# A change to a kernel

A Trainium2 kernel in raw Bass for eight cores. Each change is traced through the code before it is run; then its result is given, and at the end why.

## The inputs

From the reference program:

~~~python
kernel_name = 'mk_sandwich_d1_jaxref_1024_5518d8'
def setup_inputs(seed: int = 0):
    np.random.seed(seed)
    _w = jnp.asarray
    def _L0_attn_setup():
        import jax, jax.numpy as jnp
        from jax import lax
        import numpy as np
        D_MODEL = 1024
        D_STATE = 16
        D_CONV = 4
        EXPAND = 2
        D_INNER = EXPAND * D_MODEL
        B, L = (2, 2048)
        key = jax.random.key(seed)
        ks = jax.random.split(key, 8)
        s = 0.02
        x = jax.random.normal(ks[0], (B, L, D_MODEL), dtype=jnp.float32)
        in_proj_w = jax.random.normal(ks[1], (D_MODEL, 2 * D_INNER), dtype=jnp.float32) * s
        conv_w = jax.random.normal(ks[2], (D_INNER, 1, D_CONV), dtype=jnp.float32) * 0.2
        conv_b = jax.random.normal(ks[3], (D_INNER,), dtype=jnp.float32) * 0.02
        x_proj_w = jax.random.normal(ks[4], (D_INNER, 2 * D_STATE + 1), dtype=jnp.float32) * s
        dt_w = jax.random.normal(ks[5], (D_INNER,), dtype=jnp.float32) * 0.1
        dt_b = jnp.full((D_INNER,), -2.0, dtype=jnp.float32)
        A_log = jnp.log(jnp.broadcast_to(jnp.arange(1, D_STATE + 1, dtype=jnp.float32), (D_INNER, D_STATE)))
        Dp = jnp.ones((D_INNER,), dtype=jnp.float32)
        out_proj_w = jax.random.normal(ks[6], (D_INNER, D_MODEL), dtype=jnp.float32) * s
        return {'x': x, 'in_proj_w': in_proj_w, 'conv_w': conv_w, 'conv_b': conv_b, 'x_proj_w': x_proj_w, 'dt_w': dt_w, 'dt_b': dt_b, 'A_log': A_log, 'D': Dp, 'out_proj_w': out_proj_w}
    _L0_attn_in = _L0_attn_setup()
    def _L0_ffn_setup():
        import jax, jax.numpy as jnp
        import numpy as np
        B, L, D = (2, 2048, 1024)
        E = 15
        H = D * 1
        K = 3
        T = 1.0
        key = jax.random.key(seed)
        ks = jax.random.split(key, 12)
        s = 0.02
        return {'x': jax.random.normal(ks[0], (B, L, D), dtype=jnp.float32), 'router_W': jax.random.normal(ks[1], (D, E), dtype=jnp.float32) * s, 'router_b': jnp.zeros((E,), dtype=jnp.float32), 'sW1': jax.random.normal(ks[2], (D, H), dtype=jnp.float32) * s, 'sb1': jnp.zeros((H,), dtype=jnp.float32), 'sW2': jax.random.normal(ks[3], (H, D), dtype=jnp.float32) * s, 'sb2': jnp.zeros((D,), dtype=jnp.float32), 'eW1': jax.random.normal(ks[4], (E, D, H), dtype=jnp.float32) * s, 'eb1': jnp.zeros((E, H), dtype=jnp.float32), 'eW2': jax.random.normal(ks[5], (E, H, D), dtype=jnp.float32) * s, 'eb2': jnp.zeros((E, D), dtype=jnp.float32)}
    _L0_ffn_in = _L0_ffn_setup()
    _d = {
        "L0_attn_x": _L0_attn_in["x"],
        "L0_attn_in_proj_w": _L0_attn_in["in_proj_w"],
        "L0_attn_conv_w": _L0_attn_in["conv_w"],
        "L0_attn_conv_b": _L0_attn_in["conv_b"],
        "L0_attn_x_proj_w": _L0_attn_in["x_proj_w"],
        "L0_attn_dt_w": _L0_attn_in["dt_w"],
        "L0_attn_dt_b": _L0_attn_in["dt_b"],
        "L0_attn_A_log": _L0_attn_in["A_log"],
        "L0_attn_D": _L0_attn_in["D"],
        "L0_attn_out_proj_w": _L0_attn_in["out_proj_w"],
        "L0_ffn_router_W": _L0_ffn_in["router_W"],
        "L0_ffn_router_b": _L0_ffn_in["router_b"],
        "L0_ffn_sW1": _L0_ffn_in["sW1"],
        "L0_ffn_sb1": _L0_ffn_in["sb1"],
        "L0_ffn_sW2": _L0_ffn_in["sW2"],
        "L0_ffn_sb2": _L0_ffn_in["sb2"],
        "L0_ffn_eW1": _L0_ffn_in["eW1"],
        "L0_ffn_eb1": _L0_ffn_in["eb1"],
        "L0_ffn_eW2": _L0_ffn_in["eW2"],
        "L0_ffn_eb2": _L0_ffn_in["eb2"],
    }
    _x0 = _d["L0_attn_x"]
    _d["L0_attn_x"] = jax.random.normal(jax.random.fold_in(jax.random.key(seed), 1), (8, 2048, 1024), dtype=_x0.dtype)
    del _x0
    return _d
~~~

## The kernel

This version passes the check below. Parts that the changes do not touch are left out, as marked.

~~~python
import contextlib
import numpy as np
import concourse.bass as bass
import concourse.mybir as mybir
from concourse.bass_utils import run_bass_kernel_spmd
F32 = mybir.dt.float32
F16 = mybir.dt.float16
BF16 = mybir.dt.bfloat16
I32 = mybir.dt.int32
U32 = mybir.dt.uint32
AL = mybir.AluOpType
ACT = mybir.ActivationFunctionType
AX = mybir.AxisListType
D = 1024
DI = 2048
L = 2048
# ... lines 17 to 19 left out
T = 512
NQ = L // T
NB = L // 128
EPS = 1e-5
XR = 20
# ... lines 25 to 30 left out
LAST = 256
KC = {}
NCW = 0
# ... lines 34 to 42 left out
    def put(self, engine, step, *task):
        engine.setdefault(step, []).append(task)
        self.end = max(self.end, step + 1)
class Unit:
    def __init__(self, half, expert, part, buf, lead):
        self.half, self.expert, self.part, self.buf, self.lead = half, expert, part, buf, lead
        self.routed = expert < NE
        self.at = {}
def make_units():
    out, pieces = [], []
    def run(members, slots):
        first = len(out)
        for n, (half, expert, part, buf) in enumerate(members):
            out.append(Unit(half, expert, part, buf, n > 0))
        todo = [("mT", first, a) for a in range(2) if out[first].routed]
        for i in range(first, len(out)):
            more = i + 1 < len(out) and out[i + 1].routed
            todo += [("w1", i, c) for c in range(4)]
            todo += [("mT", i + 1, 0)] if more else []
            todo += [("w2", i, 0, 0), ("w2", i, 0, 1)]
            todo += [("mT", i + 1, 1)] if more else []
            todo += [("w2", i, 1, 0), ("w2", i, 1, 1)]
        for t in todo:
            step = next(slots)
            out[t[1]].at[(t[0],) + t[2:]] = step
            pieces.append((step, t))
        return step + 1
    def each(start, *counts):
        n = 0
        while True:
            step = start + n
            for _ in range(counts[n % len(counts)] if step < LAST + 9 else 1):
# ... lines 75 to 83 stand in the diff
    s = run([(0, 12, 0, 1)], each(max(s, LAST + 9), 1))
    s = run([(1, 15, 2, 2)], each(s, 1))
    s = run([(1, 15, 3, 2), (0, 13, 0, 0), (0, 14, 0, 1)], each(s, 1))
    run([(1, e, 0, (0, 2, 1, 3)[e % 4]) for e in range(NE)], each(s, 1))
    return out, pieces
UNITS, PIECES = make_units()
END1 = PIECES[-1][0]
def before(i):
    for k in range(i - 1, -1, -1):
        if UNITS[k].buf == UNITS[i].buf:
# ... lines 94 to 97 left out
def shared(n):
    return [i for i, u in enumerate(UNITS) if not u.routed and 4 * u.half + u.part == n][0]
# ... lines 100 to 111 left out
def make_plan():
    p = Plan()
    for tb in range(4):
# ... lines 115 to 119 left out
    for g in range(NG + 1):
        if g < NG:
            p.put(p.pe, -1, "xin", 0, g)
            p.put(p.act, -1, "ev_xin", 0, g)
# ... lines 124 to 148 stand in the diff
                p.put(p.act, t + 2, "ev_logit", q - 1, tb)
        if q == NQ:
            for tb in range(4):
                t = o + 2 + 2 * tb
                for half in range(2):
                    p.put(p.pe, t - 1 + half, "op", q - 1, half, tb)
                    p.put(p.act, t + half, "ev_op", q - 1, half, tb)
                p.put(p.dve, t, "st2", q - 1, tb)
                p.put(p.act, t + 2, "norm2", q - 1, tb)
                p.put(p.dve, t + 1, "x2", q - 1, tb)
                f = UNITS[S14].at[("w1", 0)]
# ... lines 160 to 163 left out
                p.put(p.act, n + 2, "ev_logit", q - 1, tb)
            for tb in range(4):
# ... lines 166 to 195 stand in the diff
            b, c, d = (a + 3, a + 5, a + 6) if q == 2 else (a + 6, a + 8, a + 9)
            p.put(p.dve, a, "r_max", h)
# ... lines 198 to 217 left out
    for i, u in enumerate(UNITS):
        if loads(i) and early(i):
            k = before(i)
            for m in range(2):
                for piece in range(2):
                    at = 64 + 9 if k < 0 else UNITS[k].at[("w1", 2 * piece + 1) if m == 0 else ("w2", piece, 1)] + 1
# ... lines 224 to 251 left out
        self.xt, self.xl = [], []
        for tb in range(4):
# ... lines 254 to 273 left out
def build_program():
# ... lines 275 to 282 left out
    x_in = din("x", (L, D))
    w_in = din("w_in", (8, 128, 4096))
    w_out = din("w_out", (2, 2, 128, 4096))
    pk_c = din("pk_c", (128, NCW))
# ... lines 287 to 293 left out
    e_b2 = din("e_b2", (16, D))
# ... lines 295 to 300 left out
    scr_dt = dscr("scr_dt", (NQ, T), F32)
# ... lines 302 to 307 left out
    with st:
# ... lines 309 to 314 left out
        kc = sb("kc", (128, NCW))
# ... lines 316 to 342 left out
        ds = sb("ds", (128, 4 * T))
# ... lines 344 to 350 left out
        bch = sb("bch", (32, T), F16)
        xt = sb("xt", (128, 2, D))
        xl = sb("xl", (128, 2, D), BF16)
# ... lines 354 to 356 left out
        mv2 = sb("mv2", (128, 4, 8))
        mv3 = sb("mv3", (128, 2, 4))
# ... lines 359 to 399 left out
        bcd = dte
        bcs = xr[0:16, XR - 4:XR, :].rearrange("p a n -> p (a n)").bitcast(F32)
# ... lines 402 to 406 left out
        d_c, d_f, d_m = sem("d_c"), sem("d_f"), sem("d_m")
        d_xt, d_w, d_dg, d_dd = sems("d_xt", 2), sems("d_w", 2), sems("d_dg", 2), sems("d_dd", 2)
        d_ws, d_wf, d_wx, d_wxs = sems("d_ws", 2), sems("d_wf", 2), sems("d_wx", 4), sem("d_wxs")
        d_dgs = sems("d_dgs", 6)
        d_bcs, d_dtr = sem("d_bcs"), sem("d_dtr")
        d_br, d_cr = sems("d_br", 4), sems("d_cr", 4)
        d_wo, d_ce, d_wo3, d_b1, d_cw = sem("d_wo"), sems("d_ce", 2), sems("d_wo3", 2), sem("d_b1"), sem("d_cw")
# ... lines 414 to 421 left out
        v_x2, v_out, v_chain = sem("v_x2"), sem("v_out"), sem("v_chain")
# ... lines 423 to 426 left out
        a_chain, a_fev, a_tev, a_cev = sem("a_chain"), sem("a_fev"), sem("a_tev"), sem("a_cev")
        a_n1, a_n2, a_n3, a_n4 = sem("a_n1"), sem("a_n2"), sem("a_n3"), sem("a_n4")
        a_sx, a_sz = sem("a_sx"), sem("a_sz")
        a_dt, a_a, a_rex, a_relu, a_bc = sem("a_dt"), sem("a_a"), sem("a_rex"), sem("a_relu"), sem("a_bc")
# ... lines 431 to 435 left out
            return w[:, piece * 4096:(piece + 1) * 4096]
        def diag0(g):
# ... lines 438 to 447 stand in the diff
            if q < NQ - 1:
                return xgu[:, tb, :]
            return xlnT[:, 2 * tb:2 * tb + 2, :].rearrange("p a n -> p (a n)")
# ... lines 451 to 453 left out
        def xc(h, b):
            if h == 0:
                return ds[:, (b % 2) * D:(b % 2 + 1) * D]
# ... lines 457 to 463 left out
        def fbk(task):
            return FB[od.f[task] % 2]
        XT_IX = {key: n for n, key in enumerate(od.xt)}
        XL_IX = {key: n for n, key in enumerate(od.xl)}
# ... lines 468 to 478 left out
        def u_read(i):
            return 4 * min(3, UNITS[i].at[("mT", 0)] // 64)
        LOAD_IX, RT_IX, count, n_rt = {}, {}, {}, 0
        for i, u in enumerate(UNITS):
# ... lines 483 to 487 left out
        def e_done(i, m, piece):
            return (d_ep if early(i) else d_e[UNITS[i].buf])[2 * m + piece]
        LAST_F = max(n for task, n in od.f.items())
# ... lines 491 to 497 stand in the diff
                    else:
                        sy.wait_ge(d_x2s[n % 2], X2_VAL[od.xt[n - 2]])
                        if pk == "l2":
                            sy.wait_ge(a_n3, 4 * pa + pb + 1)
                blk = 4 * a + b
                src = x_in[blk * 128:(blk + 1) * 128, :]
                sy.dma_start(xt[:, n % 2, :], src).then_inc(d_xt[n % 2], 16)
# ... lines 505 to 520 left out
            def load_dg(n):
                q, g = n // 16 + 1, n % 16
                if n >= 2:
                    sy.wait_ge(p_f, od.f[("conv", (n - 2) // 16 + 1, (n - 2) % 16)] + 1)
                sy.wait_ge(d_dgs[g % 6], 16 * (g // 6 + 1))
                sy.dma_start(dg[:, n % 2, :], scr_dg[g][:, 0:512]).then_inc(d_dg[n % 2], 16)
            def load_dd(s_):
                if s_ >= 2:
                    sy.wait_ge(p_y, 4 * (s_ - 2) + 1)
                sy.wait_ge(d_dgs[s_ % 16 % 6], 16 * (s_ % 16 // 6 + 1))
# ... lines 531 to 539 stand in the diff
                sy.dma_start(dtr[:], scr_dt[q:q + 1, :].partition_broadcast(128)).then_inc(d_dtr, 16)
            def load_b(q, j):
                if q >= 1:
# ... lines 543 to 552 left out
            def store_x2(q, tb):
                n = XT_IX[("l2", q, tb)]
                sy.wait_ge(v_x2, 4 * q + tb + 1)
                blk = 4 * q + tb
                sy.dma_start(scr_x2[blk * 128:(blk + 1) * 128, :], xt[:, n % 2, :]).then_inc(d_x2s[n % 2], 16)
            def store_x3(q, tb):
                n = XL_IX[("l2", q, tb)]
                sy.wait_ge(a_n3, 4 * q + tb + 1)
                blk = 4 * (q % 2) + tb
                sy.dma_start(scr_x3[q // 2][blk * 128:(blk + 1) * 128, :], xl[:, n % 2, :]).then_inc(d_x3s[n % 2], 16)
            def load_o3(u):
# ... lines 564 to 567 left out
                sy.dma_start(w_o3[:, u, :], scr_out[1, u]).then_inc(d_wo3[u], 16)
            def load_e(i, m, piece):
# ... lines 570 to 579 left out
                else:
                    sy.wait_ge(p_y, LAST)
                    sy.wait_ge(p_f, od.f[("op", NQ - 1, 1, 3)] + 1)
# ... lines 583 to 592 left out
            def load_xc(h, b):
                for slot in range(2):
                    sy.wait_ge(d_x2s[slot], X2_VAL[last_of(od.xt, slot, 2 * h + 1)])
# ... lines 596 to 609 left out
            def load_cg(h, b):
# ... lines 611 to 615 left out
                done = 1 + max(i for i, u in enumerate(UNITS) if u.half == h)
# ... lines 617 to 620 left out
                sy.dma_start(cg(h, b), scr_y[h].rearrange("(t k) n -> t (k n)", k=4)[128 * b:128 * (b + 1), :]
                             ).then_inc(d_xc[b], 16)
            def store_out(h, b):
# ... lines 624 to 637 stand in the diff
                sy.dma_start(scr_dg[g], diag0(g)).then_inc(d_dgs[g % 6], 16)
                if g % 4 == 3:
                    sy.wait_ge(d_wx[g // 4], 16)
                    sy.dma_start(scr_in[g // 4], w_first[:, g // 4, :]).then_inc(d_wxs, 16)
            n_xt, n_unit, n_dg, n_dd = 4, 0, 0, 0
            while n_dd < 2:
                load_dd(n_dd)
                n_dd += 1
            store_bc(0)
# ... lines 647 to 653 stand in the diff
                sy.wait_ge(d_wf[n], 16)
                sy.dma_start(scr_in[od.units[n][2]], wr[:, n, :]).then_inc(d_ws[n], 16)
            n_unit = 2
            for step in range(0, plan.end):
                s_, j_ = step // 4, step % 4
                q_, r_ = step // 64, step % 64
                if step < LAST:
                    if j_ == 0:
                        while n_dd < min(64, s_ + 2):
                            load_dd(n_dd)
                            n_dd += 1
                while n_unit < len(od.units):
# ... lines 666 to 670 left out
                        sy.wait_ge(d_wf[n_unit % 2], 16 * (n_unit // 2 + 1))
                        sy.dma_start(scr_in[u[2]], wr[:, n_unit % 2, :]).then_inc(d_ws[n_unit % 2], 16)
# ... lines 673 to 682 stand in the diff
                if step < LAST - 4 and r_ >= 61:
                    load_c(q_ + 1, r_ - 61)
                if 1 <= q_ < NQ and r_ == 0:
                    load_c(q_, 3)
                if 1 <= q_ < NQ:
# ... lines 688 to 702 stand in the diff
                    load_o3(step > LAST - 32)
                if step in (LAST - 2, LAST - 1):
                    load_xt(n_xt)
                    n_xt += 1
                if step > LAST and step - LAST in (5, 7, 9, 11):
                    tb = (step - LAST - 5) // 2
                    store_x2(NQ - 1, tb)
                    if tb < 2:
                        load_xt(n_xt)
                        n_xt += 1
                    if tb < 2:
                        store_x3(NQ - 1, tb)
# ... lines 715 to 730 left out
        def pool_prog(g):
# ... lines 732 to 736 left out
            def gather(i, a):
# ... lines 738 to 741 left out
                g.wait_ge(v_x2, u_read(i))
                for slot in range(2):
                    g.wait_ge(d_x3s[slot], X3_VAL[last_of(od.xl, slot, 2 * x.half + 1)])
# ... lines 745 to 770 left out
            def store_y(i, rw):
                x = UNITS[i]
                g.wait_ge(a_cev, 4 * i + 2 + rw + 1)
                if x.routed:
                    g.indirect_dma_start(scr_y[x.half], bass.IndirectOffsetOnAxis(sinfo[:, x.half, 2 * x.expert + rw, 2:3], 0),
                                         ysc[:, rw, :], None, bounds_check=bound, oob_is_err=False
                                         ).then_inc(d_ys[rw], 16)
                else:
                    row = 256 * x.part + 128 * rw
                    g.dma_start(scr_y[x.half].rearrange("(t k) n -> t k n", k=4)[row:row + 128, 3, :],
# ... lines 781 to 790 stand in the diff
            n_cast, n_first = 0, 2
            for step in range(0, plan.end):
# ... lines 793 to 815 left out
        def dve_prog(v):
            cnt = [0]
            def chain(inst):
                inst.then_inc(v_chain, 1)
                cnt[0] += 1
                v.wait_ge(v_chain, cnt[0])
            def stats(src, mv, done):
                v.bn_stats(bst[:, 0, :], src[:, 0:512])
                chain(v.bn_stats(bst[:, 1, :], src[:, 512:1024]))
                chain(v.bn_aggr(mv[:, 0:2], bst[:]))
                v.tensor_scalar(mv[:, 2:3], mv[:, 0:1], -1.0, None, AL.mult).then_inc(done, 1)
            def st2(q, tb):
                v.wait_ge(a_fev, od.f[("op", q, 1, tb)] + 1)
                stats(usl(q, tb), mv2[:, tb, :], v_s2)
            def x2(q, tb):
# ... lines 831 to 836 stand in the diff
                    v.wait_ge(v_x2, n + 1)
                    if tb == 0:
                        v.wait_ge(a_n3, n - 1)
                    elif tb >= 2:
                        v.wait_ge(a_n3, n - 1)
                    stats(xt[:, x_n % 2, :], mv3[:, n % 2, :], v_s3)
            def st4(h, b):
# ... lines 844 to 847 left out
                chain(v.bn_stats(bst[:, 1, :], ps[1][:]))
                chain(v.bn_aggr(mv4[:, n % 2, 0:2], bst[:]))
                v.tensor_scalar(mv4[:, n % 2, 2:3], mv4[:, n % 2, 0:1], -1.0, None, AL.mult).then_inc(v_s4, 1)
            def fin(h, b):
                n = 8 * h + b
                v.wait_ge(a_n4, n + 1)
                for dh in range(2):
                    out = xc(h, b)[:, dh * 512:(dh + 1) * 512]
                    inst = v.scalar_tensor_tensor(out, banks(h, b)[dh][:], mv4[:, n % 2, 3:4], out, AL.mult, AL.add)
# ... lines 857 to 863 left out
            def r_top(h):
# ... lines 865 to 875 left out
                for k in range(3):
                    inst = v.tensor_tensor(oh[:, k], k_ioe.unsqueeze(1).broadcast_to((128, HB, NE)),
# ... lines 878 to 886 left out
            def r_slot(h):
# ... lines 888 to 891 left out
                chain(v.tensor_scalar(slm[:], rank, CAP - 0.5, 8192.0, AL.is_gt, AL.mult))
                chain(v.tensor_add(sls[:], rank, k_ios.unsqueeze(1).broadcast_to((128, HB, NE))))
                chain(v.tensor_max(slm[:], slm[:], sls[:]))
                for k in range(3):
                    chain(v.tensor_mul(sls[:], oh[:, k], slm[:]))
                    chain(v.reduce_sum(slf[:, k, :], sls[:], AX.X))
                v.tensor_tensor(sli[:, h], slf[:], k_over.rearrange("p (k b) -> p k b", k=3), AL.min)
# ... lines 899 to 901 left out
                chain(v.reduce_max(big[:, h:h + 1], rkc[0:1, 128:128 + NE], AX.X))
                if h == 1:
# ... lines 904 to 910 stand in the diff
                v.tensor_copy(info[:, :, :, 2], k_whr[:, 1]).then_inc(k_inf, 1)
                v.memset(av[:, :, :, 0:2], 0.0)
                v.memset(bv[:, :, :, 0:2], 0.0)
                for g in range(NG):
                    if g >= 6:
                        v.wait_ge(d_dgs[g % 6], 16 * (g // 6))
                        v.wait_ge(p_f, od.f[("conv", 0, g - 6)] + 1)
                    for k in range(4):
                        v.tensor_scalar(diag0(g)[:, k * 128:(k + 1) * 128], k_eyh, k_conv_w[:, g, k:k + 1], None, AL.mult)
                    v.tensor_scalar(diag0(g)[:, 512:640], k_eyh, k_d[:, g:g + 1], None, AL.mult).then_inc(k_dia, 1)
            def dbx(step):
                s_, j = step // 4, step % 4
                q, g = s_ // 16, s_ % 16
                if j == 0:
                    v.wait_ge(a_dt, s_ + 1)
                    v.wait_ge(a_sx, 4 * q + g // 4 + 1)
# ... lines 927 to 933 left out
            def scans(step):
# ... lines 935 to 939 left out
                v.tensor_tensor_scan(hv[:].rearrange("p n t -> p (n t)"),
                                     av[:, step % 2].rearrange("p n t -> p (n t)"),
                                     bv[:, step % 2].rearrange("p n t -> p (n t)"), 0.0,
                                     AL.mult, AL.add).then_inc(v_scan, 1)
# ... lines 944 to 984 left out
        def act_prog(s):
            cnt = [0]
            def chain(inst):
                inst.then_inc(a_chain, 1)
                cnt[0] += 1
                s.wait_ge(a_chain, cnt[0])
            def rstd(mv, scale=1.0):
                chain(s.activation(mv[:, 3:4], mv[:, 1:2], ACT.Ln, bias=EPS, scale=scale))
                chain(s.activation(mv[:, 3:4], mv[:, 3:4], ACT.Exp, scale=-0.5))
                chain(s.activation(mv[:, 2:3], mv[:, 3:4], ACT.Identity, scale=mv[:, 2:3]))
            def wait_f(task):
                s.wait_ge(p_f, od.f[task] + 1)
            def stats(src, mv, junk):
                chain(s.activation(junk, src, ACT.Identity, accum_out=mv[:, 0:1]))
                chain(s.activation(mv[:, 2:3], mv[:, 0:1], ACT.Identity, scale=-1.0 / D))
                chain(s.activation(junk, src, ACT.Square, bias=mv[:, 2:3], accum_out=mv[:, 1:2]))
                rstd(mv, 1.0 / D)
            def norm1(q, tb):
                n = 4 * q + tb
# ... lines 1004 to 1018 stand in the diff
                    if pk == "l1":
                        s.wait_ge(p_f, od.f[("lnT", pq, ptb)] + 1)
                    else:
                        s.wait_ge(p_f, od.f[("x3T", pq, ptb)] + 1)
                        s.wait_ge(d_x3s[l_n % 2], X3_VAL[od.xl[l_n - 2]])
            def norm2(q, tb):
                n = 4 * q + tb
                x_n = XT_IX[("l2", q, tb)]
                mv = mv2[:, tb, :]
# ... lines 1028 to 1045 stand in the diff
                x_n, l_n = XT_IX[("l2", q, tb)], XL_IX[("l2", q, tb)]
                mv = mv3[:, n % 2, :]
                s.wait_ge(v_x2, n + 1)
                wait_xl(l_n)
                if q == NQ - 1:
# ... lines 1051 to 1057 stand in the diff
                n = 8 * h + b
                mv = mv4[:, n % 2, :]
                s.wait_ge(v_s4, n + 1)
                rstd(mv)
                s.wait_ge(d_xc[b], 48 * h + 32)
                s.activation(xc(h, b), xc(h, b), ACT.Identity, bias=mv[:, 2:3]).then_inc(a_n4, 1)
            def ev_lnT(q, tb):
                wait_f(("lnT", q, tb))
                s.copy(xlnT[:, :, tb * 128:(tb + 1) * 128],
                       fbk(("lnT", q, tb))[:].bitcast(BF16).rearrange("p (k n) -> p k n", k=8)).then_inc(a_fev, 1)
            def ev_xin(q, g):
                n = 16 * q + g
                if n >= 2:
                    s.wait_ge(p_f, od.f[("conv", (n - 2) // 16, (n - 2) % 16)] + 1)
# ... lines 1072 to 1074 left out
                wait_f(("xin", q, g))
                s.copy(carry[:, g, 0:3], fbk(("xin", q, g))[:, T - 3:T])
                s.copy(upre[:, n % 2, 3:T + 3], fbk(("xin", q, g))[:]).then_inc(a_fev, 1)
            def ev_conv(q, g):
                wait_f(("conv", q, g))
# ... lines 1080 to 1083 left out
                s.activation(xr[:, xs(q, g), :], fbk(("conv", q, g))[:], ACT.Identity,
                             bias=k_conv_b[:, g:g + 1]).then_inc(a_fev, 1)
            def silux(q, b):
                s.wait_ge(a_fev, od.f[("conv", q, 4 * b + 3)] + 1)
                sl = xs(q, 4 * b)
                s.activation(xr[:, sl:sl + 4, :], xr[:, sl:sl + 4, :], ACT.Silu).then_inc(a_sx, 1)
            def ev_zin(q, g):
                wait_f(("zin", q, g))
# ... lines 1092 to 1094 left out
                s.copy(zr[:, xs(q, g), :], fbk(("zin", q, g))[:]).then_inc(a_fev, 1)
            def siluz(q, b):
                s.wait_ge(a_fev, od.f[("zin", q, 4 * b + 3)] + 1)
                sl = xs(q, 4 * b)
                s.activation(zr[:, sl:sl + 4, :], zr[:, sl:sl + 4, :], ACT.Silu).then_inc(a_sz, 1)
            def ev_xproj(q):
# ... lines 1101 to 1108 stand in the diff
                if half == 0 and tb == 0:
                    if q < NQ - 1:
                        last = [i for i, u in enumerate(UNITS) if u.at[("w1", 3)] < od.step[task]]
                        if last:
                            s.wait_ge(p_w1, 4 * (last[-1] + 1))
                    else:
                        s.wait_ge(a_fev, od.f[("zin", q, NG - 1)] + 1)
                dst = usl(q, tb)[:, half * 512:(half + 1) * 512]
# ... lines 1117 to 1123 stand in the diff
                wait_f(task)
                n = 2 * q + tb // 2
                if n >= 1:
                    pq, ptb = (q, 1) if tb >= 2 else (q - 1, 3)
                    s.wait_ge(p_t, od.t[("logit", pq, ptb)] + 1)
                    s.wait_ge(p_w1, 4 * shared(n - 1) + 4)
                s.copy(x3t[:, :, (tb % 2) * 128:(tb % 2 + 1) * 128],
                       fbk(task)[:].bitcast(BF16).rearrange("p (k n) -> p k n", k=8)).then_inc(a_fev, 1)
            def ev_logit(q, tb):
# ... lines 1133 to 1135 left out
                s.copy(lg[:, 4 * (q % 2) + tb, :], TBK[:, 0:NE]).then_inc(a_tev, 1)
# ... lines 1137 to 1139 left out
            def ev_rank(h):
# ... lines 1141 to 1143 left out
                s.copy(rkc[:].rearrange("p (b e) -> p b e", e=16)[:, :, 0:NE],
                       TBK[:, 0:144].rearrange("p (b e) -> p b e", e=16)[:, :, 0:NE]).then_inc(a_tev, 1)
            def ev_cwT(h):
                wait_f(("cwT", h))
                s.copy(cT(h), fbk(("cwT", h))[0:16, :].bitcast(BF16).rearrange("p (b n) -> p b n", b=HB)
                       ).then_inc(a_fev, 1)
            def ev_mT(i, a):
# ... lines 1151 to 1153 left out
                s.wait_ge(v_x2, u_read(i))
                s.copy(xgT[:, :, a * 128:(a + 1) * 128],
# ... lines 1156 to 1162 stand in the diff
                    inst = s.activation(hT[:, hb, :], AB[c % 2][:, (hb % 2) * 256:(hb % 2 + 1) * 256], ACT.Relu,
                                        bias=b1[:, UNITS[i].expert, hb:hb + 1])
                inst.then_inc(a_relu, 1)
            def ev_w2(i, dh, rw):
                x = UNITS[i]
                if dh == 0 and i >= 1:
                    s.wait_ge(d_ys[rw], 16 * i)
                if x.routed:
                    s.wait_ge(d_si, 16 * (x.half + 1))
                s.wait_ge(p_c, 4 * i + 2 * dh + rw + 1)
                scale = sinfo[:, x.half, 2 * x.expert + rw, 1:2].bitcast(F32) if x.routed else 1.0
                s.activation(ysc[:, rw, dh * 512:(dh + 1) * 512], CB[rw][:], ACT.Identity, scale=scale).then_inc(a_cev, 1)
            def dtexp(step):
                s_, j = step // 4, step % 4
                q, g = s_ // 16, s_ % 16
                if j == 0:
# ... lines 1179 to 1183 left out
                    if g == NG - 1 and q < NQ - 1:
                        s.wait_ge(d_bcs, 32 * (q + 2))
                    chain(s.activation(dte[:], dtr[:], ACT.Exp, scale=k_dtw[:, g:g + 1], bias=k_dtb[:, g:g + 1]))
                    s.activation(dtv[:, s_ % 2, :], dte[:], ACT.Ln, bias=1.0).then_inc(a_dt, 1)
# ... lines 1188 to 1190 left out
                if q >= 1:
                    s.wait_ge(v_hcp, step - 63)
                    chain(s.copy(bv[:, step % 2, :, 1], h_last[:, g, 4 * j:4 * j + 4]))
                for n in range(4):
                    inst = s.activation(av[:, step % 2, n, 2:T + 2], dtv[:, s_ % 2, :], ACT.Exp,
                                        scale=k_a[:, g, 4 * j + n:4 * j + n + 1])
# ... lines 1197 to 1204 stand in the diff
                s.copy(k_rb[:], k_rbf).then_inc(k_cpy, 1)
                s.wait_ge(k_rdy, 1)
                s.activation(k_a, k_a, ACT.Identity, scale=-1.0).then_inc(k_neg, 1)
                s.wait_ge(k_neg, 1)
            s.wait_ge(d_c, 16)
# ... lines 1210 to 1257 left out
        def pe_prog(t):
            def f_free(task):
                f = od.f[task]
                if f >= 2:
                    t.wait_ge(a_fev, f - 1)
# ... lines 1263 to 1282 left out
            def proj(task, q, mg, m):
                ps = f_free(task)
                if q == 0 and mg < 4:
                    t.wait_ge(d_wx[mg], 16)
# ... lines 1287 to 1290 left out
                t.wait_ge(a_fev, od.f[("lnT", q, 3)] + 1)
# ... lines 1292 to 1294 left out
            def conv(q, g):
                n = 16 * q + g
                ps = f_free(("conv", q, g))
# ... lines 1298 to 1303 left out
                t.wait_ge(a_fev, od.f[("xin", q, g)] + 1)
                for k in range(4):
                    inst = t.matmul(ps[:], w[:, k * 128:(k + 1) * 128], upre[:, n % 2, k:k + T],
                                    start=(k == 0), stop=(k == 3))
# ... lines 1308 to 1325 stand in the diff
                t.wait_ge(v_yf, 16 * q + 16)
                for g in range(NG):
# ... lines 1328 to 1330 left out
            def x3T(q, tb):
                ps = f_free(("x3T", q, tb))
                n = XL_IX[("l2", q, tb)]
                t.wait_ge(a_n3, 4 * q + tb + 1)
                for k in range(8):
                    inst = t.transpose(ps[:].bitcast(BF16)[:, k * 128:(k + 1) * 128],
                                       xl[:, n % 2, k * 128:(k + 1) * 128], k_eye)
                inst.then_inc(p_f, 1)
            def logit(q, tb):
                t_free(("logit", q, tb))
                t.wait_ge(a_fev, od.f[("x3T", q, tb)] + 1)
# ... lines 1342 to 1379 left out
            def w1(i, c):
# ... lines 1381 to 1385 left out
                elif c == 0:
                    n = 4 * x.half + x.part
                    t.wait_ge(a_fev, od.f[("x3T", n // 2, 2 * (n % 2) + 1)] + 1)
# ... lines 1389 to 1412 left out
            def comb(h, b):
                ps = banks(h, b)
                if h == 0:
                    if b == 0:
                        t.wait_ge(a_fev, LAST_F + 1)
                    else:
                        t.wait_ge(v_out, b)
                elif b < 3:
                    if ps is FB:
                        t.wait_ge(v_out, 8)
                    elif ps is CB:
                        t.wait_ge(a_cev, 4 * len(UNITS))
                    else:
                        t.wait_ge(a_relu, 4 * len(UNITS))
# ... lines 1427 to 1429 left out
                t.wait_ge(a_fev, od.f[("cwT", h)] + 1)
# ... lines 1431 to 1476 left out
        def slow_sp(sy):
# ... lines 1478 to 1480 left out
            with sy.If_ne(flag, 0):
                for q in range(NQ):
# ... lines 1483 to 1499 left out
                    for tb in range(4):
# ... lines 1501 to 1503 left out
                        sy.dma_start(xt[:, 0, :], scr_x2[128 * n:128 * (n + 1), :]).then_inc(z_xc, 16)
                        sy.wait_ge(z_f, n + 1)
                        sy.dma_start(out_t[128 * n:128 * (n + 1), :], xt[:, 0, :]).then_inc(z_out, 16)
# ... lines 1507 to 1548 left out
        def slow_act(s):
# ... lines 1550 to 1552 left out
            with s.If_ne(flag, 0):
                for q in range(NQ):
# ... lines 1555 to 1560 left out
                    for e in range(16):
# ... lines 1562 to 1564 left out
                        for hb in range(8):
                            s.wait_ge(z_h, 8 * n + hb + 1)
                            s.activation(z_hT[:, hb, :], AB[hb % 2][:], ACT.Relu, bias=b1[:, e, hb:hb + 1]).then_inc(z_r, 1)
                    for tb in range(4):
                        n = 4 * q + tb
                        s.wait_ge(z_s, n + 1)
                        for out, src, func, scale, bias in (
# ... lines 1572 to 1574 left out
                            s.activation(out, src, func, scale=scale, bias=bias).then_inc(z_q, 1)
# ... lines 1576 to 1578 left out
                        s.activation(xt[:, 0, :], xt[:, 0, :], ACT.Identity, bias=mv4[:, 0, 2:3]).then_inc(z_n, 1)
        z_q, zq = sem("z_q"), [0]
        z_v, zv = sem("z_v"), [0]
        def slow_dve(v):
# ... lines 1583 to 1589 left out
            with v.If_ne(flag, 0):
                for q in range(NQ):
                    v.wait_ge(z_cw, 16 * (q // 2 + 1))
                    for e in range(16):
                        for tb in range(4):
                            for dh in range(2):
# ... lines 1596 to 1601 left out
                                if e == 0:
                                    v.tensor_scalar(acc, CB[dh][:], cw, None, AL.mult).then_inc(z_a, 1)
                                else:
                                    v.scalar_tensor_tensor(acc, CB[dh][:], cw, acc, AL.mult, AL.add).then_inc(z_a, 1)
                    v.wait_ge(z_a, 128 * (q + 1))
                    for tb in range(4):
# ... lines 1608 to 1614 left out
                        v.tensor_scalar(mv4[:, 0, 2:3], mv4[:, 0, 0:1], -1.0, None, AL.mult).then_inc(z_s, 1)
                        v.wait_ge(z_n, n + 1)
                        v.scalar_tensor_tensor(xt[:, 0, :], z_acc[:, tb, :], mv4[:, 0, 3:4], xt[:, 0, :],
                                               AL.mult, AL.add).then_inc(z_f, 1)
# ... lines 1619 to 1621 left out
        for i, u in enumerate(UNITS):
            if loads(i) and not early(i):
                k = before(i)
                op_end = od.step[("op", NQ - 1, 1, 3)] + 1
                for m in range(2):
                    for piece in range(2):
                        if k >= 0:
                            at = UNITS[k].at[("w1", 2 * piece + 1) if m == 0 else ("w2", piece, 1)] + 1
                        elif u.buf == 1:
                            at = LAST + 1
                        else:
                            at = op_end if (u.buf, m) != (3, 1) else comb_steps()[(0, 7)] + 1
# ... lines 1634 to 1636 left out
        for tb in range(2, 4):
# ... lines 1638 to 1670 left out
    for name, (at, n) in KC.items():
# ... lines 1672 to 1715 left out
~~~

## The check

Each version is built for the chip and then run in the instruction-level simulator with its race detector on. The run must end, and the outputs must be finite and agree with the reference within bounds. A version can fail by a data race, a semaphore race, a deadlock, NaN or inf, wrong values, a read of memory that it has not written, or a refusal by the build. The simulator fills memory that was never written with NaN and refuses most reads of bytes that still belong to an earlier tile.

## Change 1, to the kernel above

~~~diff
--- before.py
+++ after.py
@@ -75,9 +75,9 @@
                 yield step
             n = n + 1 if not LAST - 1 <= step < LAST + 8 else LAST + 9 - start
     for q in range(2):
-        run([(0, 15, 2 * q, 0)], each(64 * q + 77, 1))
-        run([(0, 15, 2 * q + 1, 0)], each(64 * q + 85, 1))
-    run([(0, e, 0, 0) for e in range(2)], each(128 + 37, 1))
+        run([(0, 15, 2 * q, 0)], each(64 * q + 83, 1))
+        run([(0, 15, 2 * q + 1, 0)], each(64 * q + 91, 1))
+    run([(0, e, 0, 0) for e in range(2)], each(128 + 43, 1))
     run([(1, 15, 0, 0)], each(192 + 13, 2))
     run([(1, 15, 1, 0)], each(192 + 17, 2))
     s = run([(0, e, 0, 0) for e in range(2, 12)], each(192 + 21, 2, 2, 3))
@@ -124,25 +124,27 @@
         if g >= 1:
             p.put(p.pe, -1, "conv", 0, g - 1)
             p.put(p.act, -1, "ev_conv", 0, g - 1)
-            if g % 4 == 0:
-                p.put(p.act, -1, "silux", 0, g // 4 - 1)
+    for b in range(4):
+        p.put(p.act, -1, "silux", 0, b)
     p.put(p.pe, -1, "xproj", 0)
     p.put(p.act, -1, "ev_xproj", 0)
     for g in range(4):
         p.put(p.pe, -1, "zin", 0, g)
         p.put(p.act, -1, "ev_zin", 0, g)
-    p.put(p.act, 1, "siluz", 0, 0)
+    p.put(p.act, -1, "siluz", 0, 0)
     for q in range(NQ + 1):
         o = q * 64
         if 1 <= q < NQ:
             for i in range(8):
-                p.put(p.pe, o + 1 + i, "op", q - 1, i // 4, i % 4)
-                p.put(p.act, o + 2 + i, "ev_op", q - 1, i // 4, i % 4)
+                n = o + 1 + i if q == NQ - 1 or i < 4 else o + 3 + i
+                p.put(p.pe, n, "op", q - 1, i // 4, i % 4)
+                p.put(p.act, n + 1, "ev_op", q - 1, i // 4, i % 4)
             for tb in range(4):
-                t = o + 11 + tb if tb < 2 else UNITS[shared(2 * q - 2)].at[("w1", 3)] + tb - 1
-                p.put(p.act, o + 8 + tb, "norm2", q - 1, tb)
-                p.put(p.dve, o + 9 + tb, "x2", q - 1, tb)
-                p.put(p.act, o + 10 + tb, "norm3", q - 1, tb)
+                n = o + 8 + tb if q == NQ - 1 else o + 11 + tb + 3 * (tb // 2)
+                t = n + 3 + 2 * (q < NQ - 1) if tb < 2 else UNITS[shared(2 * q - 2)].at[("w1", 3)] + tb - 1
+                p.put(p.act, n, "norm2", q - 1, tb)
+                p.put(p.dve, n + 1 + (q < NQ - 1), "x2", q - 1, tb)
+                p.put(p.act, n + 2 + (q < NQ - 1), "norm3", q - 1, tb)
                 p.put(p.pe, t, "x3T", q - 1, tb)
                 p.put(p.act, t + 1, "ev_x3T", q - 1, tb)
                 p.put(p.pe, t + 1, "logit", q - 1, tb)
@@ -166,30 +168,32 @@
                 p.put(p.act, o + 5 + 2 * tb if tb < 2 else f + tb - 3, "norm3", q - 1, tb)
         if q < NQ:
             for i in range(12):
-                n = o + 9 + i // 2 if q < NQ - 1 else o + 9 + i % 4 + 15 * (i // 4)
+                n = o + (13 if q else 9) + i // 2 if q < NQ - 1 else o + 9 + i % 4 + 15 * (i // 4)
                 p.put(p.pe, n, "zin", q, 4 + i)
                 p.put(p.act, n + 1, "ev_zin", q, 4 + i)
             for b in range(1, 4):
                 p.put(p.act, o + 2 + 14 * b if q < NQ - 1 else o + 15 * b, "siluz", q, b)
         if q + 1 < NQ:
             for tb in range(4):
-                n = o + 16 + (3 * tb + 1) // 2
+                n = o + (21 if q else 16) + (3 * tb + 1) // 2
                 p.put(p.act, n, "norm1", q + 1, tb)
                 p.put(p.pe, n + 1, "lnT", q + 1, tb)
                 p.put(p.act, n + 2, "ev_lnT", q + 1, tb)
+            late = q > 0
             for g in range(NG):
-                p.put(p.pe, o + 23 + 2 * g, "xin", q + 1, g)
-                p.put(p.act, o + 24 + 2 * g, "ev_xin", q + 1, g)
-                p.put(p.pe, o + 25 + 2 * g, "conv", q + 1, g)
-                p.put(p.act, o + 26 + 2 * g, "ev_conv", q + 1, g)
+                n = o + 29 + 5 * g // 3 if late else o + 23 + 2 * g
+                p.put(p.pe, n, "xin", q + 1, g)
+                p.put(p.act, n + 1, "ev_xin", q + 1, g)
+                p.put(p.pe, n + 2, "conv", q + 1, g)
+                p.put(p.act, n + 3, "ev_conv", q + 1, g)
                 if g % 4 == 3:
-                    p.put(p.act, o + 26 + 2 * g, "silux", q + 1, g // 4)
-            p.put(p.pe, o + 57, "xproj", q + 1)
-            p.put(p.act, o + 58, "ev_xproj", q + 1)
+                    p.put(p.act, n + 3, "silux", q + 1, g // 4)
+            p.put(p.pe, o + 57 + late, "xproj", q + 1)
+            p.put(p.act, o + 58 + late, "ev_xproj", q + 1)
             for g in range(4):
-                p.put(p.pe, o + 58 + g, "zin", q + 1, g)
-                p.put(p.act, o + 59 + g, "ev_zin", q + 1, g)
-            p.put(p.act, o + 62, "siluz", q + 1, 0)
+                p.put(p.pe, o + 58 + late + g, "zin", q + 1, g)
+                p.put(p.act, o + 59 + late + g, "ev_zin", q + 1, g)
+            p.put(p.act, o + 62 + late, "siluz", q + 1, 0)
         if q in (2, 4):
             h = q // 2 - 1
             a = UNITS[shared(2 * q - 2)].at[("w1", 3)] + (5 if q == 2 else 6)
@@ -438,10 +442,6 @@
             return zr[:, 8:16, :].rearrange("p a n -> p (a n)")[:, (g % 6) * 640:(g % 6 + 1) * 640]
         def xs(q, g):
             return (16 * q + g) % XR
-        def xrow(n):
-            if 2 <= n < 4:
-                return ds[:, (n - 2) * D:(n - 1) * D]
-            return xt[:, n % 2, :]
         def xg(a):
             return xgu[:, a, :]
         def usl(q, tb):
@@ -491,7 +491,7 @@
         def sp_prog(sy):
             def load_xt(n):
                 kind, a, b = od.xt[n]
-                if n >= 4:
+                if n >= 2:
                     pk, pa, pb = od.xt[n - 2]
                     if pk == "l1":
                         sy.wait_ge(a_n1, 4 * pa + pb + 1)
@@ -531,9 +531,9 @@
                 sy.dma_start(dd[:, s_ % 2, :], scr_dg[s_ % 16][:, 512:640]).then_inc(d_dd[s_ % 2], 16)
             def store_bc(q):
                 sy.wait_ge(a_bc, q + 1)
-                sy.dma_start(scr_dt[q:q + 1, :], bcd[32:33, :]).then_inc(d_bcs, 16)
                 sy.wait_ge(a_fev, od.f[("xproj", q)] + 1)
                 sy.dma_start(scr_bc[q], bch[:]).then_inc(d_bcs, 16)
+                sy.dma_start(scr_dt[q:q + 1, :], bcd[32:33, :]).then_inc(d_bcs, 16)
                 sy.wait_ge(d_bcs, 32 * (q + 1))
                 if q >= 1:
                     sy.wait_ge(a_dt, 16 * q)
@@ -624,14 +624,14 @@
                 blk = 8 * h + b
                 sy.wait_ge(v_out, blk + 1)
                 sy.dma_start(out_t[blk * 128:(blk + 1) * 128, :], xc(h, b)).then_inc(d_xc[b], 16)
-            sy.dma_start(kc[:], pk_c).then_inc(d_c, 16)
             load_xt(0)
             load_xt(1)
+            sy.dma_start(kc[:], pk_c).then_inc(d_c, 16)
             sy.dma_start(km[:], pk_m).then_inc(d_m, 16)
-            for n in range(2, 4):
-                sy.dma_start(xrow(n), x_in[n * 128:(n + 1) * 128, :]).then_inc(d_wo3[n - 2], 16)
             sy.dma_start(k_fst, pk_f).then_inc(d_f, 16)
-            sy.dma_start(bcs, e_b2).then_inc(d_b1, 16)
+            load_xt(2)
+            load_xt(3)
+            sy.dma_start(bcs, e_b2).then_inc(d_f, 16)
             sy.dma_start(b1[:].rearrange("p e n -> p (e n)"), e_b1).then_inc(d_b1, 16)
             for g in range(NG):
                 sy.wait_ge(k_dia, g + 1)
@@ -647,7 +647,7 @@
             for j in range(4):
                 load_b(0, j)
                 load_c(0, j)
-            sy.wait_ge(d_f, 16)
+            sy.wait_ge(d_f, 32)
             for h in range(2):
                 sy.dma_start(scr_si[h][0:NRT * 128, :].rearrange("(p n) c -> p (n c)", p=128), k_zero).then_inc(d_zi, 16)
             for n in range(2):
@@ -673,10 +673,10 @@
                     else:
                         load_unit(n_unit)
                     n_unit += 1
-                while n_dg < 48 and n_dg // 16 == q_ and r_ >= 20 + 2 * (n_dg % 16):
+                while n_dg < 48 and n_dg // 16 == q_ and r_ >= (25 + 5 * (n_dg % 16) // 3 if q_ else 20 + 2 * (n_dg % 16)):
                     load_dg(n_dg)
                     n_dg += 1
-                if q_ < NQ - 1 and r_ == 59:
+                if q_ < NQ - 1 and r_ == 59 + (q_ > 0):
                     store_bc(q_ + 1)
                 if step < LAST - 4 and r_ >= 60:
                     load_b(q_ + 1, r_ - 60)
@@ -688,15 +688,17 @@
                     if r_ in (3, 4):
                         load_xt(n_xt)
                         n_xt += 1
-                    if 10 <= r_ < 14:
-                        store_x2(q_ - 1, r_ - 10)
-                        if r_ < 12:
-                            load_xt(n_xt)
-                            n_xt += 1
-                    if 11 <= r_ < 15:
-                        store_x3(q_ - 1, r_ - 11)
+                    for tb in range(4):
+                        at = 10 + tb if q_ == NQ - 1 else 14 + tb + 3 * (tb // 2)
+                        if r_ == at:
+                            store_x2(q_ - 1, tb)
+                            if tb < 2:
+                                load_xt(n_xt)
+                                n_xt += 1
+                        if r_ == at + 1:
+                            store_x3(q_ - 1, tb)
                 if q_ + 1 < NQ:
-                    if r_ in (13, 14, 17, 19):
+                    if r_ in ((20, 21, 22, 24) if q_ else (13, 14, 17, 19)):
                         load_xt(n_xt)
                         n_xt += 1
                 if step in (LAST - 64 + 17, LAST - 64 + 50):
@@ -781,10 +783,6 @@
                                 ysc[:, rw, :]).then_inc(d_ys[rw], 16)
             bound = g.to_reg(4 * (L // 2) - 1)
             for mg in range(4):
-                if mg == 1:
-                    for n in range(2):
-                        g.wait_ge(d_xt[n], 16)
-                        g.wait_ge(d_wo3[n], 16)
                 g.dma_start(w_first[:, mg, :], w_in[mg]).then_inc(d_wx[mg], 16)
             for n in range(2):
                 g.dma_start(wr[:, n, :], w_in[od.units[n][2]]).then_inc(d_wf[n], 16)
@@ -831,6 +829,12 @@
                 n = 4 * q + tb
                 x_n = XT_IX[("l2", q, tb)]
                 v.wait_ge(a_n2, n + 1)
+                if q < NQ - 1:
+                    if n >= 2:
+                        v.wait_ge(a_n3, n - 1)
+                    v.scalar_tensor_tensor(xt[:, x_n % 2, :], usl(q, tb), mv2[:, tb, 3:4], xt[:, x_n % 2, :],
+                                           AL.mult, AL.add, accum_out=mv3[:, n % 2, 0:1]).then_inc(v_x2, 1)
+                    return
                 v.scalar_tensor_tensor(xt[:, x_n % 2, :], usl(q, tb), mv2[:, tb, 3:4], xt[:, x_n % 2, :],
                                        AL.mult, AL.add).then_inc(v_x2, 1)
                 if q == NQ - 1:
@@ -904,7 +908,7 @@
                     chain(v.tensor_max(big[:, 1:2], big[:, 0:1], big[:, 1:2]))
                 v.tensor_scalar(some[:, h:h + 1], big[:, h:h + 1], CAP + 0.5, None, AL.is_gt).then_inc(v_some, 1)
             def diags():
-                v.wait_ge(d_f, 16)
+                v.wait_ge(d_f, 32)
                 v.wait_ge(d_m, 16)
                 v.memset(carry[:], 0.0)
                 v.tensor_copy(info[:, :, :, 0], k_whr[:, 0])
@@ -1004,15 +1008,10 @@
                 x_n, l_n = XT_IX[("l1", q, tb)], XL_IX[("l1", q, tb)]
                 mv = mv1[:, n % 2, :]
                 wait_xl(l_n)
-                wait_xt(x_n)
-                stats(xrow(x_n), mv, xl[:, l_n % 2, :])
-                s.activation(xl[:, l_n % 2, :], xrow(x_n), ACT.Identity,
+                s.wait_ge(d_xt[x_n % 2], 16 * (x_n // 2 + 1))
+                stats(xt[:, x_n % 2, :], mv, xl[:, l_n % 2, :])
+                s.activation(xl[:, l_n % 2, :], xt[:, x_n % 2, :], ACT.Identity,
                              scale=mv[:, 3:4], bias=mv[:, 2:3]).then_inc(a_n1, 1)
-            def wait_xt(x_n):
-                if 2 <= x_n < 4:
-                    s.wait_ge(d_wo3[x_n - 2], 16)
-                else:
-                    s.wait_ge(d_xt[x_n % 2], 16 * (1 if x_n < 2 else x_n // 2))
             def wait_xl(l_n):
                 if l_n >= 2:
                     pk, pq, ptb = od.xl[l_n - 2]
@@ -1028,18 +1027,16 @@
                 if q == NQ - 1:
                     s.wait_ge(v_s2, tb + 1)
                     rstd(mv)
-                    wait_xt(x_n)
+                    s.wait_ge(d_xt[x_n % 2], 16 * (x_n // 2 + 1))
                     s.activation(xt[:, x_n % 2, :], xt[:, x_n % 2, :], ACT.Identity, bias=mv[:, 2:3]).then_inc(a_n2, 1)
                     return
-                chain(s.activation(mv[:, 0:1], mv[:, 4:5], ACT.Identity, bias=mv[:, 5:6]))
-                chain(s.activation(mv[:, 2:3], mv[:, 0:1], ACT.Identity, scale=-1.0 / D))
+                chain(s.activation(mv[:, 0:1], mv[:, 4:5], ACT.Identity, scale=-1.0 / D))
+                chain(s.activation(mv[:, 2:3], mv[:, 5:6], ACT.Identity, scale=-1.0 / D, bias=mv[:, 0:1]))
                 chain(s.activation(mv[:, 0:1], mv[:, 2:3], ACT.Square))
-                chain(s.activation(mv[:, 1:2], mv[:, 6:7], ACT.Identity, bias=mv[:, 7:8]))
-                chain(s.activation(mv[:, 1:2], mv[:, 1:2], ACT.Identity, scale=1.0 / D))
-                chain(s.activation(mv[:, 0:1], mv[:, 0:1], ACT.Identity, scale=-1.0, bias=mv[:, 1:2]))
-                chain(s.copy(mv[:, 1:2], mv[:, 0:1]))
+                chain(s.activation(mv[:, 0:1], mv[:, 0:1], ACT.Identity, scale=-1.0, bias=mv[:, 6:7]))
+                chain(s.activation(mv[:, 1:2], mv[:, 0:1], ACT.Identity, bias=mv[:, 7:8]))
                 rstd(mv)
-                wait_xt(x_n)
+                s.wait_ge(d_xt[x_n % 2], 16 * (x_n // 2 + 1))
                 s.activation(xt[:, x_n % 2, :], xt[:, x_n % 2, :], ACT.Identity, bias=mv[:, 2:3]).then_inc(a_n2, 1)
             def norm3(q, tb):
                 n = 4 * q + tb
@@ -1051,7 +1048,10 @@
                     s.wait_ge(v_s3, tb + 1)
                     rstd(mv)
                 else:
-                    stats(xt[:, x_n % 2, :], mv, xl[:, l_n % 2, :])
+                    chain(s.activation(mv[:, 2:3], mv[:, 0:1], ACT.Identity, scale=-1.0 / D))
+                    chain(s.activation(xl[:, l_n % 2, :], xt[:, x_n % 2, :], ACT.Square, bias=mv[:, 2:3],
+                                       accum_out=mv[:, 1:2]))
+                    rstd(mv, 1.0 / D)
                 s.activation(xl[:, l_n % 2, :], xt[:, x_n % 2, :], ACT.Identity,
                              scale=mv[:, 3:4], bias=mv[:, 2:3]).then_inc(a_n3, 1)
             def norm4(h, b):
@@ -1101,8 +1101,8 @@
                 wait_f(("xproj", q))
                 if q >= 1:
                     s.wait_ge(d_bcs, 32 * q)
-                s.copy(bcd[32:33, :], fbk(("xproj", q))[32:33, :]).then_inc(a_bc, 1)
-                s.copy(bch[:], fbk(("xproj", q))[0:32, :]).then_inc(a_fev, 1)
+                s.copy(bch[:], fbk(("xproj", q))[0:32, :]).then_inc(a_bc, 1)
+                s.copy(bcd[32:33, :], fbk(("xproj", q))[32:33, :]).then_inc(a_fev, 1)
             def ev_op(q, half, tb):
                 task = ("op", q, half, tb)
                 wait_f(task)
@@ -1117,7 +1117,7 @@
                 if q == NQ - 1:
                     s.copy(dst, fbk(task)[:]).then_inc(a_fev, 1)
                     return
-                chain(s.activation(dst, fbk(task)[:], ACT.Square, accum_out=mv2[:, tb, 6 + half:7 + half]))
+                chain(s.activation(dst, fbk(task)[:], ACT.Square, scale=1.0 / 32, accum_out=mv2[:, tb, 6 + half:7 + half]))
                 s.activation(dst, fbk(task)[:], ACT.Identity, accum_out=mv2[:, tb, 4 + half:5 + half]).then_inc(a_fev, 1)
             def ev_x3T(q, tb):
                 task = ("x3T", q, tb)
@@ -1156,7 +1156,7 @@
                        TBK[:].bitcast(BF16).rearrange("p (k n) -> p k n", k=8)).then_inc(a_tev, 1)
             def relu(i, c):
                 if i == 0 and c == 0:
-                    s.wait_ge(d_b1, 32)
+                    s.wait_ge(d_b1, 16)
                 s.wait_ge(p_w1, 4 * i + c + 1)
                 s.wait_ge(p_c, 4 * i)
                 for hb in (2 * c, 2 * c + 1):
@@ -1197,8 +1197,7 @@
                 inst.then_inc(a_a, 1)
             def consts():
                 s.activation(k_a, k_a, ACT.Exp).then_inc(k_rdy, 1)
-                s.wait_ge(d_f, 16)
-                s.wait_ge(d_b1, 32)
+                s.wait_ge(d_f, 32)
                 s.copy(k_b2[:], bcs)
                 s.copy(k_xp[:], k_xpf)
                 s.copy(k_rw[:], k_rwf)
@@ -1308,18 +1307,17 @@
                 inst.then_inc(p_f, 1)
             def xproj(q):
                 ps = f_free(("xproj", q))
+                t.wait_ge(a_sx, 4 * q + 4)
                 if q == 0:
                     t.wait_ge(k_cpy, 1)
                 for g in range(NG):
-                    if g % 4 == 0:
-                        t.wait_ge(a_sx, 4 * q + g // 4 + 1)
                     inst = t.matmul(ps[0:33, :], k_xp[:, g, :], xr[:, xs(q, g), :], start=(g == 0), stop=(g == NG - 1))
                 inst.then_inc(p_f, 1)
             def op(q, half, tb):
                 ps = f_free(("op", q, half, tb))
                 if q == NQ - 1 and half == 1:
                     for u in range(2):
-                        t.wait_ge(d_wo3[u], 32)
+                        t.wait_ge(d_wo3[u], 16)
                     w = [w_o3[:, u, :].rearrange("p (g n) -> p g n", g=8) for u in range(2)]
                 else:
                     w = [unit(("o", q, half, u)).rearrange("p (g n) -> p g n", g=8) for u in range(2)]
~~~

### Trace

1. The hunks, in the diff's order.
 - `make_units`: shared units of half 0 start at 64q+83 and 64q+91 (were +77 and +85), routed experts 0 and 1 at 128+43.
 - `make_plan`, step -1: `silux` moves after all convs; `siluz` goes to step -1.
 - `make_plan`, op/norm2/x2/norm3/x3T: new steps for q = 1, 2.
 - `make_plan`, zin, norm1, lnT, xin, conv, xproj: shifted for q > 0.
 - `xrow` removed; tiles 2 and 3 go through `xt` with `d_xt`, so `ds` and `d_wo3` lose that use.
 - `store_bc` and `ev_xproj`: order of `bch` and `bcd` swapped.
 - Prologue: `e_b2` now increments `d_f` (waits 32); `d_b1` waits 16; `d_wo3` waits 16.
 - SP steps for dg, bc, x2, x3 and xt shifted.
 - Pool waits on `d_xt` and `d_wo3` removed.
 - DVE `x2` gets `accum_out` into `mv3`; `norm2` and `norm3` statistics rewritten; `ev_op` Square gets scale 1/32.
 - PE `xproj` waits once on `a_sx`.

2. Shared unit times. `each(64 * q + 83, 1)` yields 83, 84, 85, ... for q = 0. `run` on an unrouted unit takes `w1` c = 0..3 first, so `("w1", 3)` is at 86. For plan q = 1 (o = 64), `shared(0)` is that unit, so 86 = o+22. For plan q = 2 it is 150, again o+22. For plan q = 3, `each(192 + 13, 2)` is unchanged.

3. Steps of quarter 0's tail in plan q = 1. `n = o + 11 + tb + 3 * (tb // 2)` puts `norm2` at o+11, 12, 16, 17; `x2` two later, at o+13, 14, 18, 19; `norm3` at n+3, so o+14, 15, 19, 20. `x3T` for tb 0, 1 is at n+5: o+16, 17. For tb 2, 3 it is `at[("w1", 3)] + tb - 1`: o+23 and o+24, which is PE steps 87 and 88.

4. Slot handover of `xt`. SP at r = 14 stores x2(0,0) and loads the tile for tb 2, whose `load_xt` waits for `a_n3` of tb 0 (ACT o+14); norm2 of tb 2 is at o+16. The l1 loads at r = 20, 21, 22, 24 serve norm1 at o+21, 23, 24, 26; the third needs norm1 of tb 0 and the fourth norm1 of tb 1, both placed earlier. These agree.

5. Slot handover of `xl`. Does norm1 find its slot free? The ACT order of `xl` writers in this segment is norm3(0,0) 78, norm3(0,1) 79, norm3(0,2) 83, norm3(0,3) 84, then norm1(2,0) at `o + 21` = 85. The buffer has two slots, and `wait_xl(l_n)` looks at `od.xl[l_n - 2]`, which is ("l2", 0, 2). Its branch is `s.wait_ge(p_f, od.f[("x3T", pq, ptb)] + 1)`: ACT stops in norm1(2,0) until PE has run x3T(0,2), at PE step 87.

6. What does PE do before step 87? `p.put(p.pe, n + 1, "lnT", q + 1, tb)` with n = 85 puts lnT(2,0) at PE step 86. It transposes the `xl` tile that norm1(2,0) writes. The body of lnT is left out, but it needs that tile, and x3T shows the matching form with `a_n3`; for lnT the increment is `a_n1`. So PE at step 86 waits for norm1(2,0), and norm1(2,0) waits for x3T(0,2) at PE step 87. PE issues in program order, so neither moves.

7. Check against the version before, in case the step arithmetic is off by one. There w1 c = 3 was at 80, x3T(0,2) at 81, norm1(2,0) at 80 and lnT(2,0) at 81. Both PE tasks sat in step 81, and the x3T `put` precedes the lnT `put` within the same iteration of q, so x3T ran first. The change moves x3T by 6 and lnT by 5, which reverses the pair. For tb 1, lnT(2,1) and x3T(0,3) now both fall at step 88 with x3T put first, so only tb 0 is crossed.

8. Could `od.xl` be numbered in another order? Slots alternate by that number, and the norm3 and norm1 steps rise strictly: 78, 79, 83, 84, 85. Any numbering by program order gives x3(0,2) as the predecessor. The same crossing recurs at plan q = 2 (x3T at 151, lnT at 150).

9. Prologue. `load_xt(2)` waits `a_n1` ≥ 1 and SP issues the `e_b2` load after it, while `consts` waits `d_f` ≥ 32. This closes only if ACT runs norm1(0,0) and norm1(0,1) before `consts()`; that call is left out. `d_f` is waited at its full 32 in the printed places, so two DMAs sharing it do no harm there.

10. `store_bc` waits for both `a_bc` and the `a_fev` of xproj before either store, so the swap is covered. `dtexp` at g = 15 waits `d_bcs` ≥ 32(q+2) and needs ev_xproj(q+1), now at o+59, to come earlier on ACT; the dtexp placement is left out.

11. Statistics. Square with scale 1/32 accumulates x²/1024, so `mv[6]+mv[7]` is the mean square. `mv[0:1]` holds mean², negated and added to it: the variance is right. In `norm3`, `mv[:, 0:1]` is the DVE sum, ordered by `v.wait_ge(a_n3, n - 1)` before the write and `s.wait_ge(v_x2, n + 1)` before the read. No wrong value shows.

12. Weighing. The statistics and the DMA handovers hold. The PE/ACT cycle of steps 5 to 7 rests on fixed program orders and arises on every schedule, at step 86, ahead of any output. The forecast is that ACT in norm1(2,0) and PE in lnT(2,0) wait on each other for ever. Steps 9 and 10 could only add further hangs of the same class.

Verdict before the run: it deadlocks (chance of passing: 6 in 100).

### Result

The version deadlocked.

~~~text
DeadlockException: Deadlock detected!
simulate(): machine quiescent with 5 timeline(s) still parked — deadlock:
  Core 0: ACT waits for PE, PE waits for ACT.
  The program has branches, so an instruction said to be still to come may never run.
  Core 0: ACT is stuck at I-3867 (EventSemaphore, just before kernel.py:1002): p_f (Sem220) is 116 and must be >= 118. PE I-16893 (Matmult, kernel.py:1279) would add 1, but comes 8 instructions after I-16885, where PE is stuck; 145 more instructions would add to it.
  Core 0: PE is stuck at I-16885 (EventSemaphore, just before kernel.py:1279): a_n1 (Sem209) is 8 and must be >= 9. ACT I-3882 (Activation, kernel.py:1013) would add 1, but comes 15 instructions after I-3867, where ACT is stuck; 7 more instructions would add to it.
  Core 0: SP is stuck at I-343 (EventSemaphore, just before kernel.py:504): a_n1 (Sem209) is 8 and must be >= 9. ACT I-3882 (Activation, kernel.py:1013) would add 1, but comes 15 instructions after I-3867, where ACT is stuck; 7 more instructions would add to it.
  Core 0: PL is stuck at I-1746 (EventSemaphore, just before kernel.py:803): v_hc (Sem198) is 86 and must be >= 89. DVE I-10633 (TensorTensor, kernel.py:954) would add 1, but comes 10 instructions after I-10623, where DVE is stuck; 169 more instructions would add to it.
  Core 0: DVE is stuck at I-10623 (EventSemaphore, just before kernel.py:944): a_a (Sem216) is 86 and must be >= 87. ACT I-3894 (Activation, kernel.py:1195) would add 1, but comes 27 instructions after I-3867, where ACT is stuck; 169 more instructions would add to it.
~~~

## Trying a fix

Steps 5 to 7 found this fault. ACT wants `p_f` 118 from x3T(0,2) while it is 116; PE, in lnT(2,0), wants `a_n1` 9 while it is 8. The repair must put lnT no earlier than x3T: base 22 restores the former spacing.

~~~diff
--- before.py
+++ after.py
@@ -176,5 +176,5 @@
         if q + 1 < NQ:
             for tb in range(4):
-                n = o + (21 if q else 16) + (3 * tb + 1) // 2
+                n = o + (22 if q else 16) + (3 * tb + 1) // 2
                 p.put(p.act, n, "norm1", q + 1, tb)
                 p.put(p.pe, n + 1, "lnT", q + 1, tb)
~~~

lnT(2,0) moves to PE step 87, where x3T(0,2) is put first; plan q = 2 gets the same order at step 151. The last `ev_lnT` falls at o+29, the step of the first xin, as both fell at o+23 before the change. SP's tile loads keep their order. The remaining risk is a later fault in the shifted xproj, `store_bc` or ring handovers, which the early deadlock hid. Chance of passing: 80 in 100.

The patched version passed the check.

The pass confirms the cure: with base 22, lnT(2,0) shares PE step 87 with x3T(0,2), which is put first. No wait is added or loosened. It gives up one step between the last `ev_lnT` and the first xin. Starting the first shared unit at 64q+82 would, by the same arithmetic, also uncross the pair (not run). The other hunks were not tested alone, and the patched version was not run on a chip.

## Why change 1 failed

The rule comes from the code: engines issue in order, so two crossed semaphore waits between two of them never resolve. The same waits stood in the passing kernel; what protected it was only that both PE tasks fell in one step and the x3T `put` came first.

A chip would hang too: the Trainium skill's hang guide names unsatisfiable semaphore waits as a cause.

The trace in hindsight. The forecast of the trace was right. Steps 5, 6 and 7 decided it, and they hold.

Step 6 rested on the left-out body of lnT; the message's `a_n1` wait of PE confirms it. Step 8 inferred the numbering of `od.xl`, and the awaited count fits it. Step 9's doubt about `consts()` is settled as harmless in the simulator by the failing run itself, which got past it: PE's xproj of quarter 0 waits for `k_cpy`, which `consts` raises after its wait on `d_f`. Step 10's doubt about the `d_bcs` wait is settled there too: the patched version leaves ev_xproj at o+59 and ran to the end.

To carry over. When a change moves tasks in a static schedule for in-order engines, compute for each reused slot the step of its last reader on one engine and of the new tile's consumer on that same engine, and check that the reader still comes first, down to the order of the puts within one step.
